# A change to a kernel

A Trainium2 kernel in raw Bass for eight cores. Each change is traced through the code before it is run; then its result is given, and at the end why.

## The inputs

From the reference program:

~~~python
kernel_name = 'mk_recurrent_d4_jaxref_1024_0c06dc'
~~~

The reference program's inputs, by name, type and shape, before any split over the cores:

~~~text
L0_attn_x: float32 [8, 2048, 1024]
L0_attn_W_in: float32 [1024, 4096]
L0_attn_conv_w: float32 [2048, 1, 4]
L0_attn_conv_b: float32 [2048]
L0_attn_W_x: float32 [2048, 96]
L0_attn_W_dt: float32 [64, 2048]
L0_attn_b_dt: float32 [2048]
L0_attn_A_log: float32 [2048, 16]
L0_attn_D: float32 [2048]
L0_attn_W_out: float32 [2048, 1024]
L0_ffn_U1: float32 [1024, 256]
L0_ffn_V1: float32 [256, 4096]
L0_ffn_b1: float32 [4096]
L0_ffn_U2: float32 [4096, 256]
L0_ffn_V2: float32 [256, 1024]
L0_ffn_b2: float32 [1024]
L1_attn_Wq_l: float32 [1024, 1024]
L1_attn_Wk_l: float32 [1024, 1024]
L1_attn_Wv_l: float32 [1024, 1024]
L1_attn_Wo_l: float32 [1024, 1024]
L1_attn_Wq_g: float32 [1024, 1024]
L1_attn_Wk_g: float32 [1024, 1024]
L1_attn_Wv_g: float32 [1024, 1024]
L1_attn_Wo_g: float32 [1024, 1024]
L1_ffn_Wr: float32 [8, 1024]
L1_ffn_We: float32 [8, 1024, 1024]
L2_attn_w_qkv: float32 [3072, 1024]
L2_attn_w_out: float32 [1024, 1024]
L2_ffn_gate_w: float32 [8, 1024]
L2_ffn_w1: float32 [8, 1024, 4096]
L2_ffn_w2: float32 [8, 4096, 1024]
L3_attn_wq: float32 [1024, 1024]
L3_attn_bq: float32 [1024]
L3_attn_wk: float32 [1024, 1024]
L3_attn_bk: float32 [1024]
L3_attn_wv: float32 [1024, 1024]
L3_attn_bv: float32 [1024]
L3_attn_wo: float32 [1024, 1024]
L3_attn_bo: float32 [1024]
L3_ffn_W_r: float32 [1024, 1024]
L3_ffn_W_k: float32 [1024, 1024]
L3_ffn_W_v: float32 [1024, 1024]
L3_ffn_mu_r: float32 [1024]
L3_ffn_mu_k: float32 [1024]
~~~

## The kernel

This version passes the check below. Parts that the changes do not touch are left out, as marked.

~~~python
import numpy as np
from contextlib import ExitStack, contextmanager
import concourse.bass as bass
import concourse.mybir as mybir
from concourse.bass_utils import run_bass_kernel_spmd
F32 = mybir.dt.float32
BF16 = mybir.dt.bfloat16
I32 = mybir.dt.int32
U32 = mybir.dt.uint32
AF = mybir.ActivationFunctionType
ALU = mybir.AluOpType
AX = mybir.AxisListType
D = 1024
T = 2048
# ... lines 15 to 17 left out
NH = 16
HD = 64
NTT = T // 128
class Prog:
# ... lines 22 to 37 left out
    def new_sem(self, name):
        if name not in self.names:
            self.names.add(name)
            self.scopes[-1].append(name)
        return name
# ... lines 43 to 85 left out
    def dma(self, eng, sem, out, in_, *after, slow=False):
        return self.start(eng, sem, lambda e: e.dma_start(
            out=out, in_=in_, allow_slow_non_contiguous=slow), *after)
# ... lines 89 to 97 left out
    def scatter(self, sem, dst_d, idx, in_, *after, last_row=None):
        skip = {} if last_row is None else {"bounds_check": last_row, "oob_is_err": False}
        return self.start("gpsimd", sem, lambda e: e.indirect_dma_start(
            dst_d, bass.IndirectOffsetOnAxis(ap=idx.bitcast(U32), axis=0), in_, None, **skip), *after)
# ... lines 102 to 108 left out
    def mm(self, out, lhsT, rhs, start, stop, *after, tok=False):
        return self.op("tensor", lambda e: e.matmul(out, lhsT, rhs, start=start, stop=stop),
                       *after, tok=tok)
    def tp(self, out, in_, ident, *after, tok=False):
        return self.op("tensor", lambda e: e.transpose(out, in_, ident), *after, tok=tok)
    def act(self, out, in_, func, *after, bias=0.0, scale=1.0):
        return self.op("scalar", lambda e: e.activation(
            out=out, in_=in_, func=func, bias=bias, scale=scale), *after)
# ... lines 117 to 122 left out
    def tt(self, eng, out, in0, in1, op, *after):
        return self.op(eng, lambda e: e.tensor_tensor(
            out=out, in0=in0, in1=in1, op=op), *after)
# ... lines 126 to 128 left out
    def cp(self, eng, out, in_, *after):
        if eng == "scalar":
            return self.act(out, in_, AF.Copy, *after)
        return self.op(eng, lambda e: e.tensor_copy(out=out, in_=in_), *after)
    def ms(self, eng, out, val, *after):
        return self.op(eng, lambda e: e.memset(out, val), *after)
    def rec(self, out, in_, *after):
        return self.op("vector", lambda e: e.reciprocal(out=out, in_=in_), *after)
class Ring:
    def __init__(self, bufs, sems=None):
        self.bufs = bufs
        self.sems = sems
        self.free = [[] for _ in bufs]
        self.i = -1
    def take(self):
        self.i = (self.i + 1) % len(self.bufs)
        return self.i, self.bufs[self.i], self.free[self.i]
    def done(self, i, *toks):
        self.free[i] = list(toks)
def build_program(active=(0, 1, 2, 3)):
    nc = bass.Bass("TRN2", target_bir_lowering=False)
    es = ExitStack()
    def din(name, shape, dtype=F32):
        return nc.dram_tensor(name, shape, dtype, kind="ExternalInput").ap()
    x_in = din("x", [T, D])
    W = {}
# ... lines 155 to 169 left out
    for nm in ("q_l", "k_l", "v_l", "o_l", "q_g", "k_g", "v_g", "o_g"):
# ... lines 171 to 178 left out
    for nm in ("q", "k", "v", "o"):
# ... lines 180 to 186 left out
    for nm, shape, dt in (("k_blk", [128, 128], F32), ("k_low", [128, 128], F32),
                          ("k_bits", [128, 32], I32), ("k_iota", [128, 512], F32),
                          ("k_tok", [128, NTT, 2], F32), ("k_sel2", [2, 2], F32),
                          ("k_selc", [8, 8, 128], F32), ("k_vmask", [128, D], F32),
                          ("k_ltri", [128, 128], F32), ("k_tokid", [128, NTT], I32)):
        W[nm] = din(nm, shape, dt)
    y_out = nc.dram_tensor("y", [T, D], F32, kind="ExternalOutput").ap()
    P = Prog(nc, es)
# ... lines 195 to 205 left out
    def sb(st, name, shape, dt):
        return st.enter_context(nc.sbuf_tensor(name, shape, dt))
    def ps(st, name, n, cols=512, dt=F32):
        return [st.enter_context(nc.psum_tensor(f"{name}{i}", [128, cols], dt))
                for i in range(n)]
    def ring(st, name, n, shape, dt, dma=False):
        bufs = [sb(st, f"{name}{i}", shape, dt) for i in range(n)]
        sems = [P.new_sem(f"{name}{i}") for i in range(n)] if dma else None
        return Ring(bufs, sems)
    def load(rg, eng, src, view=None, extra=()):
        i, buf, free = rg.take()
        dst = buf[:] if view is None else view(buf)
        return i, buf, P.dma(eng, rg.sems[i], dst, src, free, list(extra))
    def ln_tiles(st, tag, x_d, emit_tile, x_tok=()):
# ... lines 220 to 246 left out
        for tt in range(5):
            fetch(tt)
        for tt in range(NTT + 1):
# ... lines 250 to 253 left out
    def ln_transposed(tag, x_d, xnT, x_tok=(), xn_d=None):
        with P.phase() as st:
# ... lines 256 to 260 left out
            def emit_tile(tt, ob, a, release):
# ... lines 262 to 265 left out
                ev = P.cp("scalar", xnT[:, :, tt * 128:(tt + 1) * 128],
# ... lines 267 to 277 left out
    def build_wT(stage, pt, w_rows, dst, engs=("vector", "scalar"), first=()):
        toks = []
        for rb in range(8):
# ... lines 281 to 287 left out
            ev = P.cp(engs[rb % 2], dst[:, :, rb * 128:(rb + 1) * 128],
# ... lines 289 to 294 left out
    def col_load(eng, sem, dst, vec):
        return P.dma(eng, sem, dst, vec.rearrange("(k p) -> p k", p=128), slow=True)
    def norm_ctx(pC, last, cfree, cu, rc, bc, cb, rs_d, out_rows):
        i, cub, free = cu.take()
        a = P.cp("vector", cub[:], pC[0:65, :], last, free)
        cfree[:] = [a]
        r, rcb, rf = rc.take()
        t = P.dma("sync", rc.sems[r], rcb[:].rearrange("p (q k) -> p q k", q=1),
                  cub[64:65, :].rearrange("q (p k) -> q p k", k=8), a, rf)
        yield
        b_ = P.rec(rcb[:], rcb[:], t)
        t2 = P.dma("sync", P.new_sem(rc.sems[r] + "d"),
                   rs_d[r].rearrange("(p k) -> p k", k=8), rcb[:], b_)
        yield
        j, bcb, f2 = bc.take()
        t3 = P.dma("sync", bc.sems[j], bcb[:], bcast_rows(rs_d[r], 1024, 64), t2, f2)
        rc.done(r, t3)
        yield
        m, cbb, f3 = cb.take()
        o = P.tt("gpsimd", cbb[:], cub[0:64, :], bcb[:], ALU.mult, t3, f3)
        cu.done(i, o, t)
        bc.done(j, o)
# ... lines 317 to 322 stand in the diff
                gens.remove(g)
    def layer0_new(x_d, y_d):
        TC = 512
        g_d = nc.dram_tensor("l0_g", [T, D], BF16).ap()
        xc_d = nc.dram_tensor("l0_xc", [DI, T], BF16).ap()
        bc_d = nc.dram_tensor("l0_bc", [2 * DS, T], BF16).ap()
        win_v = W["l0_win"].rearrange("(k p) m -> p k m", p=128)
        with P.phase() as st0:
# ... lines 331 to 335 left out
            for j, nm in ((4, "l0_convb"), (5, "l0_bdt"), (6, "l0_d")):
                P.dma("sync", "l0c", cols[:, :, j:j + 1],
                      W[nm].rearrange("(k p one) -> p k one", p=128, one=1), slow=True)
# ... lines 339 to 364 left out
            with P.phase() as st:
# ... lines 366 to 400 left out
                def gate():
                    for nb in range(4):
                        c0 = nb * 512
# ... lines 404 to 444 left out
                        for t4 in range(4):
# ... lines 446 to 460 left out
                            w = P.dma("sync", gb.sems[gi], g_d[c0 + t4 * 128:c0 + (t4 + 1) * 128, :], gbb[:], a)
# ... lines 462 to 516 left out
                for nb in range(4):
# ... lines 518 to 526 left out
                    w = P.dma("sync", bcs.sems[i], bc_d[:, bs], bb[:], b_)
# ... lines 528 to 536 left out
            with P.phase() as st:
# ... lines 538 to 548 left out
                wo = sb(st, "l0wo", [128, 16, D], BF16)
# ... lines 550 to 569 left out
                cfree = [[] for _ in range(8)]
# ... lines 571 to 591 left out
                def prep(m):
# ... lines 593 to 599 left out
                    i, eb, ef = ea.take()
# ... lines 601 to 651 left out
                def carry_out():
                    c, p, hi, hb, t, a = carries.pop(0)
                    e_ = P.cp("scalar", hst[:, c, 2 * p:2 * p + 2], hb[:, :, TC - 1], t)
# ... lines 655 to 730 left out
                two = []
# ... lines 732 to 740 left out
                for m in range(NM):
# ... lines 742 to 747 left out
                    for p in range(8):
# ... lines 749 to 754 left out
                        hi, hb, hf = hR.take()
# ... lines 756 to 802 left out
    def layer1_new(x_d, y_d):
        NE, CAP, NS = 8, 769, 7
        SL = NS * 128
        xn_d = nc.dram_tensor("l1_xn", [T, D], BF16).ap()
        ctx_d = nc.dram_tensor("l1_ctx", [D, T], BF16).ap()
        tok_d = nc.dram_tensor("l1_tok", [NE * SL, 1], I32).ap()
        eo_d = nc.dram_tensor("l1_eo", [NE * CAP, D], BF16).ap()
        with P.phase() as st1:
            dsti = sb(st1, "l1_dst", [128, NTT, 2], I32)
            dstg = sb(st1, "l1_dsg", [128, NTT, 2], I32)
            wts = sb(st1, "l1_wts", [128, NTT, 2], F32)
            zi = sb(st1, "l1_zi", [128, NE * SL // 128], I32)
            gcb = sb(st1, "l1_gcb", [8, 2, D], BF16)
            selc = sb(st1, "l1_selc", [8, 8, 128], BF16)
            xnT = sb(st1, "l1_xnT", [128, 8, T], BF16)
            P.new_sem("l1z")
            a = P.ms("vector", zi[:], 0)
            P.new_sem("l1y")
# ... lines 821 to 827 stand in the diff
            phA = P.phase()
            stA = phA.__enter__()
            wr = sb(stA, "l1wr", [8, D], BF16)
            io8 = sb(stA, "l1io", [128, 8], F32)
            ltr = sb(stA, "l1ltr", [128, 128], F32)
            toki = sb(stA, "l1tk", [128, NTT], I32)
            wb3 = [sb(stA, f"l1w{n}", [128, 8, D], BF16) for n in "vqk"]
# ... lines 835 to 841 left out
            for n, nm in enumerate(("v", "q", "k")):
                P.new_sem(f"l1w{n}")
                tw3.append(P.dma("gpsimd", f"l1w{n}", wb3[n][:],
                                 W["l1_w" + nm + "_l"].rearrange("(k p) m -> p k m", p=128)))
# ... lines 846 to 848 left out
                    out=mT[:, 0, dc, :], in_=xnT[:, dc, :].rearrange("p (c t) -> p c t", c=8), axis=AX.X))
            with P.phase() as st:
                pS = Ring([st.enter_context(nc.psum_tensor(f"l1S{i}", [128, 1024], F32))
# ... lines 852 to 868 stand in the diff
                i8 = sb(st, "l1i8", [128, NTT, 8], U32)
                fi = sb(st, "l1fi", [128, NTT, 2], F32)
                oh = sb(st, "l1oh", [128, 2, NTT, 8], F32)
# ... lines 872 to 884 left out
                def route():
# ... lines 886 to 955 left out
                    b_ = P.stt(d1[:], d1[:], float(NE * NS), kp[:], ALU.mult, ALU.add, b_, a)
                    b_ = P.tt("vector", d1[:], d1[:], po[:], ALU.add, b_, c)
                    tds = P.cp("vector", dsti[:], d1[:], b_)
                    for tt in range(NTT):
                        for j in range(2):
                            P.scatter("l1s", tok_d, dsti[:, tt, j:j + 1], toki[:, tt:tt + 1],
                                      tds, tz0, tk_, last_row=NE * SL - 1)
                        yield
# ... lines 964 to 970 stand in the diff
                        for kk in range(8):
# ... lines 972 to 979 stand in the diff
                pair = {}
                def project(p):
                    iq, Qb, qfree = Qa.take()
                    ik, Kb, kfree = Ka.take()
                    tq, tk = [], []
                    for n, dst, dfree, tl_ in ((1, Qb, qfree, tq), (2, Kb, kfree, tk)):
                        for nb in range(4):
                            k, pb_, free = pP.take()
                            for kk in range(8):
                                last = P.mm(pb_[:], wb3[n][:, kk, p * 128:(p + 1) * 128],
                                            xnT[:, kk, nb * 512:(nb + 1) * 512],
                                            kk == 0, kk == 7, free, tw3[n], tok=(kk == 7))
                            a = P.cp("vector", dst[:, nb * 512:(nb + 1) * 512], pb_[:], last, dfree)
# ... lines 993 to 997 left out
                tiles = [(h, c2_) for h in range(NH) for c2_ in range(4)]
                ex = {}
                cfree = []
                def emit_S(n):
# ... lines 1002 to 1005 left out
                    for u in range(4):
                        ch, jt = c2_ * 2 + u // 2, u % 2
                        last = P.mm(pb_[:, u * 256:(u + 1) * 256],
                                    Kb[r0:r0 + 64, ch * 256 + jt * 128:ch * 256 + (jt + 1) * 128],
                                    Qb[r0:r0 + 64, ch * 256:(ch + 1) * 256],
                                    True, True, free, tq, tk, tok=(u == 3))
                    i, eb, efree = eR.take()
                    a = P.act(eb[:], pb_[:], AF.Exp, last, efree, scale=0.125)
                    pS.done(k, a)
                    ex[n] = (i, eb, a)
# ... lines 1016 to 1018 left out
                def emit_AV(n):
                    h, c2_ = tiles[n]
                    i, eb, t = ex.pop(n)
# ... lines 1022 to 1034 stand in the diff
                gen = None
                LAG = 2
                for n in range(len(tiles) + LAG):
                    if n < len(tiles):
# ... lines 1039 to 1049 left out
                    step_all(norms)
# ... lines 1051 to 1053 left out
                while norms:
                    step_all(norms)
                P.barrier()
# ... lines 1057 to 1072 stand in the diff
                sT = sb(st, "l1sT", [128, 8, 8], BF16)
                sTf = sb(st, "l1sTf", [128, 8, 8], F32)
                qT = sb(st, "l1gqT", [128, 8, 8], BF16)
# ... lines 1076 to 1089 left out
                gv_d = nc.dram_tensor("l1_gv", [8, D], BF16).ap()
# ... lines 1091 to 1097 left out
                def gather(n):
                    j, gb, gfree = xg.take()
                    gq.append((j, gb, P.gather(xg.sems[j], gb[:], xn_d, ti[:, n:n + 1], gfree, tti)))
                tq_ = []
                def turn():
# ... lines 1103 to 1109 left out
                    ev = P.cp("vector", xb_[:].rearrange("p k t -> p (k t)"), pb_[:], last, free)
                    pt.done(k, ev)
                    tq_.append((i, xb_, ev))
                NT_ = NE * NS
                for n in range(3):
                    gather(n)
                P.new_sem("l1m")
# ... lines 1117 to 1132 stand in the diff
                        yield
                    tm = P.ts("vector", mT[:].rearrange("p a k c -> p (a k c)"),
                              mT[:].rearrange("p a k c -> p (a k c)"), 1.0 / 256, None, ALU.mult, None, tm)
# ... lines 1136 to 1148 left out
                    yield from small(wo, mcb, lambda p_, l: P.tt("vector", sTf[:], p_, mT[:, 0], ALU.add, l, tm), two, tmc)
                    ts_ = out.pop()
# ... lines 1151 to 1220 left out
                    for hf in range(2):
                        k, pb_, free = pg.take()
                        for q4 in range(4):
                            kk = hf * 4 + q4
                            last = P.tp(pb_[0:8, q4 * 128:(q4 + 1) * 128], sTf[:, kk, :], identf[:],
                                        ts_, tid, free, tok=(q4 == 3))
# ... lines 1227 to 1229 left out
                        for kk in range(8):
                            last = P.mm(pb_[0:8, :], cgT[:, kk, :], wg[0][:, kk, hf * 512:(hf + 1) * 512],
# ... lines 1232 to 1235 left out
                        pg.done(k, t2)
                        hs = slice(hf * 512, (hf + 1) * 512)
                        a = P.cp("vector", gcb[:, 0, hs], gcf[:, hs], t2)
# ... lines 1239 to 1244 stand in the diff
                    e_, s7 = divmod(n, NS)
                    if s7 == 0:
                        wi, wb, tw = wq_.pop(0)
# ... lines 1248 to 1254 left out
                    for hf in range(2):
# ... lines 1256 to 1260 left out
                        ev = P.cp("scalar" if hf else "vector", ob[0:rows, hs], pb_[0:rows, :], last, of)
                        po_.done(k, ev)
# ... lines 1263 to 1266 left out
                    w = P.dma("sync", ob_.sems[q], eo_d[e_ * CAP + s7 * 128:e_ * CAP + s7 * 128 + rows, :],
# ... lines 1268 to 1276 left out
            with P.phase() as st:
# ... lines 1278 to 1285 left out
                def back(tt):
                    out = []
                    for j in range(2):
                        i, gb, free = rg.take()
                        out.append((i, gb, P.gather(rg.sems[i], gb[:], eo_d, dstg[:, tt, j:j + 1], free)))
# ... lines 1291 to 1331 left out
    def layer2_new(x_d, y_d):
        NE, KC = 8, 512
        xn_d = nc.dram_tensor("l2_xn", [T, D], BF16).ap()
        ctx_d = nc.dram_tensor("l2_ctx", [D, T], BF16).ap()
        o_d = nc.dram_tensor("l2_o", [T, D], F32).ap()
        tok_d = nc.dram_tensor("l2_tok", [NE * KC + NE * (T + 4), 2], I32).ap()
        with P.phase() as st2:
            lst = sb(st2, "l2_lst", [128, NE * 4, 2], I32)
            idx_i = sb(st2, "l2_idx", [128, NE * 4], I32)
            gat = sb(st2, "l2_gat", [128, NE * 4], F32)
            zer = sb(st2, "l2_zero", [128, D], F32)
            wo = sb(st2, "l2wo", [128, 8, D], BF16)
            to = []
            w1 = ring(st2, "l2w1", 6, [128, 8, 512], BF16, dma=True)
            w1q = []
            def load1(ex, fc):
                i, b_, t = load(w1, "gpsimd", W["l2_w1"][ex].rearrange(
                    "(k p) f -> p k f", p=128)[:, :, fc * 512:(fc + 1) * 512])
                w1q.append((i, b_, t))
            zt = P.ms("gpsimd", zer[:], 0.0)
            P.new_sem("l2z")
            phA = P.phase()
            stA = phA.__enter__()
            xnT = sb(stA, "l2_xnT", [128, 8, T], BF16)
            stage = ring(stA, "l2sg", 4, [128, D], BF16, dma=True)
            gw = sb(stA, "l2gw", [8, D], BF16)
            P.new_sem("l2c")
            tg = P.dma("gpsimd", "l2c", gw[:], W["l2_gw"])
            first = [load(stage, "gpsimd", W["l2_wqkv"][2 * D + 128 * rb:2 * D + 128 * rb + 128, :])
                     for rb in range(4)]
# ... lines 1362 to 1369 stand in the diff
                out=tri[:], in_=tri[:], pattern=[[1, 128]], compare_op=ALU.is_ge,
                fill=0.0, channel_multiplier=-1), ta)
            identf = sb(stA, "l2_idf", [128, 128], F32)
            ta = P.ms("vector", identf[:], 1.0)
# ... lines 1374 to 1376 left out
            probs = sb(stA, "l2_probs", [128, NTT, 8], F32)
            with P.phase() as st:
                pt = Ring(ps(st, "l2pt", 2, 1024, BF16))
                pm = Ring(ps(st, "l2pm", 4))
                pl = Ring(ps(st, "l2pl", 2))
# ... lines 1382 to 1384 left out
                nm = sb(st, "l2nm", [128, NTT], F32)
# ... lines 1386 to 1400 left out
                a = P.op("vector", lambda e: e.reduce_max(out=nm[:], in_=lgp, axis=AX.X), last)
                a = P.tt("vector", lg[:], lgp, nm[:].unsqueeze(2).to_broadcast([128, NTT, 8]),
                         ALU.subtract, a)
                pl.done(k, a)
                a = P.act(lg[:], lg[:], AF.Exp, a)
# ... lines 1406 to 1409 left out
                for tt in range(NTT):
                    for hf in range(2):
                        k, pb_, free = pm.take()
                        for kk in range(8):
# ... lines 1414 to 1421 stand in the diff
                pS = Ring([st.enter_context(nc.psum_tensor(f"l2S{i}", [128, 1024], F32))
                           for i in range(2)])
                pC = st.enter_context(nc.psum_tensor("l2C", [128, 1024], F32))
                pP = Ring(ps(st, "l2P", 2))
                wt = ring(st, "l2wt", 3, [128, 8, 128], BF16)
# ... lines 1427 to 1438 stand in the diff
                bits = sb(st, "l2bits", [128, 32], I32)
                cand = sb(st, "l2cand", [128, 1], I32)
                tmp = sb(st, "l2tmp", [128, 1], I32)
# ... lines 1442 to 1451 left out
                rf = sb(st, "l2rf", [128, 3, NTT, 8], F32)
                dst = sb(st, "l2dst", [128, NTT, 8], I32)
                pay = sb(st, "l2pay", [128, NTT, 8, 2], I32)
# ... lines 1455 to 1462 stand in the diff
                P.dma("sync", "l2d", io8[:], W["k_iota"][:, 0:8])
                tc_ = P.dma("sync", "l2d", toki[:], W["k_tokid"])
                def route():
# ... lines 1466 to 1472 left out
                    P.ms("vector", on[:], 1.0)
                    a = P.ms("vector", cand[:], 0)
# ... lines 1475 to 1532 left out
                    b_ = P.cp("vector", dst[:], rf[:, 1], b_)
                    c = P.ts("vector", ri[:, 0], dst[:], 127, None, ALU.bitwise_and, None, b_)
                    d = P.ts("vector", ri[:, 1], dst[:], 7, None, ALU.logical_shift_right, None, b_)
                    yield
                    c = P.cp("vector", rf[:, 1], ri[:, 0], c, d)
                    d = P.cp("vector", rf[:, 2], ri[:, 1], d)
                    c = P.stt(rf[:, 1], rf[:, 1], 32.0, rf[:, 2], ALU.mult, ALU.add, c, d)
                    d = P.cp("vector", dst[:, :, 0:1], toki[:].unsqueeze(2), tc_, b_)
                    d = P.cp("vector", rf[:, 2], dst[:, :, 0:1].to_broadcast([128, NTT, 8]), c, d)
                    d = P.stt(rf[:, 2], io8[:].unsqueeze(1).to_broadcast([128, NTT, 8]), float(T), rf[:, 2],
                              ALU.mult, ALU.add, d)
                    d = P.stt(rf[:, 2], rf[:, 2], float(NE * KC), rf[:, 0], ALU.add, ALU.mult, d, a)
                    a = P.tt("vector", rf[:, 1], rf[:, 1], rf[:, 2], ALU.add, c, d)
                    a = P.stt(rf[:, 1], io8[:].unsqueeze(1).to_broadcast([128, NTT, 8]), 4.0, rf[:, 1],
                              ALU.mult, ALU.add, a, tc_)
                    tds = P.cp("vector", dst[:], rf[:, 1], a)
                    P.cp("vector", pay[:, :, :, 0], toki[:].unsqueeze(2).to_broadcast([128, NTT, 8]), tc_)
                    tpy = P.cp("vector", pay[:].bitcast(F32)[:, :, :, 1], probs[:], tpr)
# ... lines 1551 to 1562 stand in the diff
                def project(p):
                    iq, Qb, qfree = Qa.take()
                    ik, Kb, kfree = Ka.take()
                    tq, tk = [], []
                    for off, dst, dfree, tl_ in ((0, Qb, qfree, tq), (D, Kb, kfree, tk)):
# ... lines 1568 to 1576 left out
                        ev = P.cp("vector", wtb[:].rearrange("p k m -> p (k m)"), pv, last, wfree)
                        pP.done(k, ev)
                        yield
                        for nb in range(4):
# ... lines 1581 to 1592 left out
                def build_wo():
                    for rb in range(8):
# ... lines 1595 to 1603 left out
                        ev = P.cp("vector", wo[:, :, rb * 128:(rb + 1) * 128],
# ... lines 1605 to 1610 left out
                cfree = []
                def emit_S(n):
                    h, ih, jt = tiles[n]
                    iq, Qb, tq, ik, Kb, tk = pair[h // 2]
                    r0 = (h % 2) * 64
                    c0 = max(0, jt * 128 - ih * 1024)
                    k, pb_, free = pS.take()
                    last = None
                    for b2 in range(2):
                        lo, hi = max(c0, b2 * 512), b2 * 512 + 512
                        if lo >= hi:
                            continue
                        last = P.mm(pb_[:, lo:hi], Kb[r0:r0 + 64, jt * 128:(jt + 1) * 128],
                                    Qb[r0:r0 + 64, ih * 1024 + lo:ih * 1024 + hi],
                                    True, True, free, tq, tk, tok=(b2 == 1))
                    i, eb, efree = eR.take()
                    a = P.act(eb[:, c0:1024], pb_[:, c0:1024], AF.Exp, last, efree, scale=0.125)
                    pS.done(k, a)
                    if jt * 128 >= ih * 1024:
                        a = P.tt("vector", eb[:, c0:c0 + 128], eb[:, c0:c0 + 128], tri[:],
                                 ALU.mult, a, ttri)
                    ex[n] = (i, eb, a, c0)
                    if h % 2 == 1 and ih == 1 and jt == 15:
                        Qa.done(iq, last)
                        Ka.done(ik, last)
                def emit_AV(n):
                    h, ih, jt = tiles[n]
                    i, eb, t, c0 = ex.pop(n)
                    for b2 in range(2):
# ... lines 1640 to 1651 stand in the diff
                gen = None
                rt_ = route()
                LAG = 3
                for n in range(len(tiles) + LAG):
                    if n < len(tiles):
                        h, ih, jt = tiles[n]
                        if h % 2 == 0 and ih == 0 and jt == 0:
                            if gen is not None:
                                for _ in gen:
                                    pass
                            gen = project(h // 2 + 1) if h // 2 + 1 < 8 else build_wo()
                        emit_S(n)
                        if 200 <= n < 206:
                            load1(0, n - 200)
                        if gen is not None and next(gen, "end") == "end":
                            gen = None
                        next(rt_, None)
                    if n >= LAG:
                        emit_AV(n - LAG)
                    step_all(norms)
                for _ in rt_:
                    pass
                while norms:
                    step_all(norms)
                P.barrier()
            phA.__exit__(None, None, None)
            with P.phase() as st:
                pt = Ring(ps(st, "l2xt", 1, 1024, BF16))
                ph = Ring(ps(st, "l2xh", 3))
                po = Ring(ps(st, "l2xo", 4))
                xg = ring(st, "l2xg", 4, [128, D], BF16, dma=True)
                xT = ring(st, "l2xgT", 2, [128, 8, KC], BF16)
                w2 = ring(st, "l2w2", 6, [128, 8, 512], BF16, dma=True)
                hT = sb(st, "l2hT", [128, 32, KC], BF16)
                hfree = []
                ou = ring(st, "l2ou", 6, [128, D], F32, dma=True)
                eb = {}
                def gather(ex):
                    i, xb_, free = xT.take()
                    toks = []
                    for b4 in range(4):
                        j, gb, gfree = xg.take()
                        c = ex * 4 + b4
                        toks.append((j, gb, P.gather(xg.sems[j], gb[:], xn_d, idx_i[:, c:c + 1], gfree)))
                    eb[ex] = (i, xb_, free, toks)
                def turn(ex):
                    i, xb_, free, toks = eb[ex]
                    out = []
                    for b4, (j, gb, tl) in enumerate(toks):
# ... lines 1701 to 1705 left out
                        ev = P.cp("vector", xb_[:, :, b4 * 128:(b4 + 1) * 128],
                                  pb_[:].rearrange("p (k t) -> p k t", k=8), last, free)
                        pt.done(k, ev)
                        out.append(ev)
                    eb[ex] = (i, xb_, out)
                w2q = []
                def load2(ex, hf, fc):
                    i, b_, t = load(w2, "gpsimd", W["l2_w2"][ex].rearrange(
                        "(f p) d -> p f d", p=128)[:, fc * 8:(fc + 1) * 8, hf * 512:(hf + 1) * 512])
                    w2q.append((i, b_, t))
                sc_t = []
                gather(0)
                for c in range(6):
                    load2(0, c // 4, c % 4)
                turn(0)
                for ex in range(NE):
                    i, xb_, tx = eb.pop(ex)
                    hts = []
                    for fc in range(8):
                        wi, wb, tw = w1q.pop(0)
                        for f4 in range(4):
# ... lines 1727 to 1730 left out
                            a = P.act(hT[:, fc * 4 + f4, :], pb_[:], AF.Gelu, last, hfree)
                            ph.done(k, a)
                            hts.append(a)
                        w1.done(wi, last)
                        n1g = ex * 8 + fc + 6
                        if n1g < NE * 8:
                            load1(n1g // 8, n1g % 8)
# ... lines 1738 to 1743 left out
                    for hf in range(2):
                        chunks = []
                        for pr_ in range(2):
# ... lines 1747 to 1764 left out
                            for u in range(2):
# ... lines 1766 to 1772 left out
                                if hf == 1:
                                    prev = list(sc_t) if b4 == 0 else []
                                    c = ex * 4 + b4
                                    w = P.scatter_add(ou.sems[oi], o_d, idx_i[:, c:c + 1], ob[:], a, prev)
# ... lines 1777 to 1784 left out
            with P.phase() as st:
                pm = Ring(ps(st, "l2om", 6))
                cT = sb(st, "l2cT", [128, 8, T], BF16)
                ctk = []
                for nb in range(4):
                    P.new_sem(f"l2ct{nb}")
# ... lines 1791 to 1825 left out
    def layer3_new(x_d, y_d):
        g_d = nc.dram_tensor("l3_g", [T, D], BF16).ap()
        ctx_d = nc.dram_tensor("l3_ctx", [D, T], BF16).ap()
        with P.phase() as st3:
            xnT = sb(st3, "l3_xnT", [128, 8, T], BF16)
            ln_transposed("l3", x_d, xnT)
            V = sb(st3, "l3_V", [128, NTT, NH, 65], BF16)
# ... lines 1833 to 1837 left out
            ones1 = P.ms("gpsimd", V[:, :, :, 64:65].rearrange("p a b c -> p (a b c)"), 1.0)
            with P.phase() as st:
# ... lines 1840 to 1856 left out
                for tt in range(NTT):
                    for hf in range(2):
# ... lines 1859 to 1863 left out
                        ev = P.tt("vector", V[:, tt, hf * 8:hf * 8 + 8, 0:64],
# ... lines 1865 to 1883 left out
                for nb in range(4):
                    c0 = nb * 512
# ... lines 1886 to 1920 left out
                    for t4 in range(4):
                        tt = nb * 4 + t4
                        gi, gb, gfree = g2.take()
                        for hf in range(2):
# ... lines 1925 to 1938 left out
                            j, ob, f3 = o2.take()
# ... lines 1940 to 1950 left out
            wo = xnT[:, 0:4, :].rearrange("p a (b t) -> p (a b) t", b=2)
            to = []
            with P.phase() as st:
                pS = Ring([st.enter_context(nc.psum_tensor(f"l3S{i}", [128, 1024], F32))
                           for i in range(2)])
                pC = st.enter_context(nc.psum_tensor("l3C", [128, 1024], F32))
# ... lines 1957 to 1967 left out
                cu = ring(st, "l3cu", 2, [65, 1024], F32)
                rc = ring(st, "l3rc", 2, [128, 8], F32, dma=True)
                rs_d = nc.dram_tensor("l3_rs", [2, 1024], F32).ap()
# ... lines 1971 to 1982 left out
                def project(pr):
# ... lines 1984 to 2023 left out
                    for u in range(2):
# ... lines 2025 to 2048 left out
                        for v in range(2):
                            rg, n, dst, dfree = bufs[u][v]
                            for l_ in range(2):
                                row = 64 + 2 * v + l_
                                w_ = P.dma("sync", rg.sems[n], dst[row:row + 1, :].rearrange("q (j p) -> q j p", p=128),
# ... lines 2054 to 2162 left out
            with P.phase() as st:
# ... lines 2164 to 2169 left out
                for nb in range(4):
                    P.new_sem(f"l3ct{nb}")
# ... lines 2172 to 2268 left out
~~~

## The check

Each version is built for the chip and then run in the instruction-level simulator with its race detector on. The run must end, and the outputs must be finite and agree with the reference within bounds. A version can fail by a data race, a semaphore race, a deadlock, NaN or inf, wrong values, a read of memory that it has not written, or a refusal by the build. The simulator fills memory that was never written with NaN and refuses most reads of bytes that still belong to an earlier tile. The race detector takes semaphore waits and drains, with what follows from them, as order. Queue order serves between TensorE's matmuls and transposes, except in the row-tile case below; on another engine it does not order a compute instruction's write after an earlier compute instruction's read, whatever the distance. It also counts as data races, when nothing orders them, two engines on one PSUM bank and 32-partition quadrant, reads included; two matmuls from different row tiles of one tiling mode into one bank and quadrant; and two Pool instructions in which different Q7 cores both read or both write the same 16 partitions, the cores being counted from each operand's start partition. A wait on an engine's compute instruction covers its earlier compute instructions. Most reads of SBUF or PSUM bytes last written under another tensor's name are refused, padding included.

## Change 1, to the kernel above

~~~diff
--- before.py
+++ after.py
@@ -317,6 +317,27 @@
         yield
         w = P.dma("sync", cb.sems[m], out_rows, cbb[:], o)
         cb.done(m, w)
+    def v_cols(V, jt, h):
+        return V[:, jt, h // 2, h % 2 * 64:h % 2 * 64 + 128]
+    def v_store(V, tt, hf):
+        return V[:, tt, hf * 4:hf * 4 + 4, :].rearrange("p a (b c) -> p a b c", b=3)[:, :, 0:3:2, :]
+    def norm_act(pC, h, last, cfree, cu, rr, cb, out_rows):
+        c0 = h % 2 * 64
+        i, cub, free = cu.take()
+        a = P.cp("vector", cub[:], pC[:], last, free)
+        cfree[:] = [a]
+        yield
+        j, rb, rf = rr.take()
+        b_ = P.act(rb[c0:c0 + 64, :], cub[64 - c0:128 - c0, :], AF.Ln, a, rf)
+        b_ = P.act(rb[c0:c0 + 64, :], rb[c0:c0 + 64, :], AF.Exp, b_, scale=-1.0)
+        yield
+        m, cbb, f3 = cb.take()
+        o = P.tt("gpsimd", cbb[c0:c0 + 64, :], cub[c0:c0 + 64, :], rb[c0:c0 + 64, :], ALU.mult, b_, f3)
+        cu.done(i, o)
+        rr.done(j, o)
+        yield
+        w = P.dma("sync", cb.sems[m], out_rows, cbb[c0:c0 + 64, :], o)
+        cb.done(m, w)
     def step_all(gens):
         for g in list(gens):
             if next(g, "end") == "end":
@@ -821,7 +842,7 @@
             tz0 = P.dma("sync", "l1z", tok_d.rearrange("(p k) o -> p (k o)", p=128), zi[:], a)
             tz = P.dma("gpsimd", "l1y", selc[:], W["k_selc"])
             mT = sb(st1, "l1_mT", [128, 2, 8, 8], F32)
-            we = ring(st1, "l1we", 2, [128, 8, D], BF16, dma=True)
+            we = ring(st1, "l1we", 1, [128, 8, D], BF16, dma=True)
             wq_ = []
             def load_we(e_):
                 wq_.append(load(we, "gpsimd", W["l1_we"][e_].rearrange("(k p) m -> p k m", p=128)))
@@ -852,17 +873,15 @@
                            for i in range(2)])
                 pC = st.enter_context(nc.psum_tensor("l1C", [128, 1024], F32))
                 pP = Ring(ps(st, "l1P", 2))
-                V = sb(st, "l1_V", [128, NTT, NH, 65], BF16)
+                V = sb(st, "l1_V", [128, NTT, 8, 192], BF16)
                 Qa = ring(st, "l1Q", 2, [128, T], BF16)
                 Ka = ring(st, "l1K", 2, [128, T], BF16)
                 eR = ring(st, "l1e", 3, [128, 1024], BF16)
                 norms = []
-                cu = ring(st, "l1cu_", 3, [65, 1024], F32)
-                rc = ring(st, "l1rc", 3, [128, 8], F32, dma=True)
-                bc = ring(st, "l1bc", 2, [64, 1024], F32, dma=True)
-                cb = ring(st, "l1cb", 2, [64, 1024], BF16, dma=True)
-                rs_d = nc.dram_tensor("l1_rs", [3, 1024], F32).ap()
-                ones1 = P.ms("gpsimd", V[:, :, :, 64:65].rearrange("p a b c -> p (a b c)"), 1.0)
+                cu = ring(st, "l1cu_", 3, [128, 1024], F32)
+                rr = ring(st, "l1rr", 2, [128, 1024], F32)
+                cb = ring(st, "l1cb", 2, [128, 1024], BF16, dma=True)
+                ones1 = P.ms("gpsimd", V[:, :, :, 64:128], 1.0)
                 wrT = sb(st, "l1wrT", [128, 8, 8], BF16)
                 lg = sb(st, "l1lg", [128, NTT, 8], F32)
                 v8 = sb(st, "l1v8", [128, NTT, 8], F32)
@@ -964,7 +983,6 @@
                 rt_ = route()
                 next(rt_)
                 load_we(0)
-                load_we(1)
                 for tt in range(NTT):
                     for hf in range(2):
                         k, pb_, free = pP.take()
@@ -972,8 +990,8 @@
                             last = P.mm(pb_[:], xnT[:, kk, tt * 128:(tt + 1) * 128],
                                         wb3[0][:, kk, hf * 512:(hf + 1) * 512], kk == 0, kk == 7,
                                         free, tw3[0], tok=(kk == 7))
-                        ev = P.cp("scalar", V[:, tt, hf * 8:hf * 8 + 8, 0:64],
-                                  pb_[:].rearrange("p (h e) -> p h e", h=8), last)
+                        ev = P.cp("scalar", v_store(V, tt, hf),
+                                  pb_[:].rearrange("p (a b c) -> p a b c", a=4, b=2), last)
                         pP.done(k, ev)
                         next(rt_, None)
                 tv = ev
@@ -1022,13 +1040,13 @@
                     o = (c2_ % 2) * 512
                     for u in range(4):
                         ch, jt = c2_ * 2 + u // 2, u % 2
-                        last = P.mm(pC[0:65, o + (u // 2) * 256:o + (u // 2 + 1) * 256],
-                                    V[:, ch * 2 + jt, h, :], eb[:, u * 256:(u + 1) * 256],
+                        last = P.mm(pC[:, o + (u // 2) * 256:o + (u // 2 + 1) * 256],
+                                    v_cols(V, ch * 2 + jt, h), eb[:, u * 256:(u + 1) * 256],
                                     jt == 0, jt == 1, t, ones1, tv,
                                     cfree if c2_ % 2 == 0 else None, tok=(u == 3))
                     eR.done(i, last)
                     if c2_ % 2 == 1:
-                        norms.append(norm_ctx(pC, last, cfree, cu, rc, bc, cb, rs_d, ctx_d[
+                        norms.append(norm_act(pC, h, last, cfree, cu, rr, cb, ctx_d[
                             64 * h:64 * h + 64, (c2_ // 2) * 1024:(c2_ // 2 + 1) * 1024]))
                 for _ in project(0):
                     pass
@@ -1057,16 +1075,14 @@
             phA.__exit__(None, None, None)
             cT = sb(st1, "l1_cT", [128, 8, T], BF16)
             wo = sb(st1, "l1_wo", [128, 8, D], BF16)
-            P.new_sem("l1wo")
-            two = P.dma("gpsimd", "l1wo", wo[:], W["l1_wo_l"].rearrange("(k p) m -> p k m", p=128))
             ctk = []
-            for nb in range(4):
-                P.new_sem(f"l1ct{nb}")
-                ctk.append(P.dma("sync", f"l1ct{nb}", cT[:, :, nb * 512:(nb + 1) * 512],
-                                 ctx_d.rearrange("(k p) t -> p k t", p=128)[:, :, nb * 512:(nb + 1) * 512]))
+            two = []
             with P.phase() as st:
                 pt = Ring(ps(st, "l1xt", 2, 1024, BF16))
                 po_ = Ring(ps(st, "l1xo", 4))
+                more = ring(st, "l1wf", 1, [128, 8, D], BF16, dma=True)
+                we = Ring(we.bufs + more.bufs, we.sems + more.sems)
+                we.i = 0
                 pg = Ring(ps(st, "l1pg", 2))
                 wg = [sb(st, f"l1g{n}", [128, 8, D], BF16) for n in "qkv"]
                 mcb = sb(st, "l1mcb", [128, 8, 8], BF16)
@@ -1117,16 +1133,26 @@
                 P.new_sem("l1go")
                 tmk = P.dma("gpsimd", "l1m", msk[:], W["k_vmask"])
                 twg = []
-                for n, nm in enumerate(("q", "k", "v")):
+                P.new_sem("l1wo")
+                for n in range(4):
+                    P.new_sem(f"l1ct{n}")
                     P.new_sem(f"l1g{n}")
-                    twg.append(P.dma("gpsimd", f"l1g{n}", wg[n][:],
-                                     W["l1_w" + nm + "_g"].rearrange("(k p) m -> p k m", p=128)))
                 a = P.ms("vector", identf[:], 1.0)
                 tid = P.op("gpsimd", lambda e: e.affine_select(
                     out=identf[:], in_=identf[:], pattern=[[-1, 128]], compare_op=ALU.is_equal,
                     fill=0.0, channel_multiplier=1), a)
                 tgcs = []
                 def summaries():
+                    for nb in range(4):
+                        ctk.append(P.dma("sync", f"l1ct{nb}", cT[:, :, nb * 512:(nb + 1) * 512],
+                                         ctx_d.rearrange("(k p) t -> p k t", p=128)[:, :, nb * 512:(nb + 1) * 512]))
+                        yield
+                    two.append(P.dma("gpsimd", "l1wo", wo[:], W["l1_wo_l"].rearrange("(k p) m -> p k m", p=128)))
+                    yield
+                    for n, nm in enumerate(("q", "k", "v")):
+                        twg.append(P.dma("gpsimd", f"l1g{n}", wg[n][:],
+                                         W["l1_w" + nm + "_g"].rearrange("(k p) m -> p k m", p=128)))
+                        yield
                     for dc in range(8):
                         tm = P.op("vector", lambda e, dc=dc: e.reduce_sum(
                             out=mT[:, 1, dc, :], in_=cT[:, dc, :].rearrange("p (c t) -> p c t", c=8), axis=AX.X), ctk)
@@ -1239,6 +1265,7 @@
                         tgc = P.tt("vector", gcb[:, 1, hs], gcf[:, hs], gcb[:, 0, hs], ALU.subtract, a)
                         yield
                     tgcs.append(tgc)
+                load_we(1)
                 sm_ = summaries()
                 turn()
                 for n in range(NT_):
@@ -1362,8 +1389,8 @@
             ln_transposed("l2", x_d, xnT, xn_d=xn_d)
             for tt in range(NTT):
                 oz = P.dma("sync", "l2z", o_d[tt * 128:(tt + 1) * 128, :], zer[:], zt)
-            V = sb(stA, "l2_V", [128, NTT, NH, 65], BF16)
-            ones1 = P.ms("gpsimd", V[:, :, :, 64:65].rearrange("p a b c -> p (a b c)"), 1.0)
+            V = sb(stA, "l2_V", [128, NTT, 8, 192], BF16)
+            ones1 = P.ms("gpsimd", V[:, :, :, 64:128], 1.0)
             tri = sb(stA, "l2_tri", [128, 128], BF16)
             ta = P.ms("vector", tri[:], 1.0)
             ttri = P.op("gpsimd", lambda e: e.affine_select(
@@ -1414,8 +1441,9 @@
                             last = P.mm(pb_[:], xnT[:, kk, tt * 128:(tt + 1) * 128],
                                         wv[:, kk, hf * 512:(hf + 1) * 512], kk == 0, kk == 7,
                                         free, tV[hf * 4:hf * 4 + 4], tok=(kk == 7))
-                        ev = P.cp("vector" if hf else "scalar", V[:, tt, hf * 8:hf * 8 + 8, 0:64],
-                                  pb_[:].rearrange("p (h e) -> p h e", h=8), last)
+                        ev = P.cp("vector" if hf else "scalar",
+                                  v_store(V, tt, hf),
+                                  pb_[:].rearrange("p (a b c) -> p a b c", a=4, b=2), last)
                         pm.done(k, ev)
                 P.barrier()
             with P.phase() as st:
@@ -1427,12 +1455,10 @@
                 Qa = ring(st, "l2Q", 2, [128, T], BF16)
                 Ka = ring(st, "l2K", 2, [128, T], BF16)
                 eR = ring(st, "l2e", 6, [128, 1024], BF16)
-                cu = ring(st, "l2cu", 2, [65, 1024], F32)
-                rc = ring(st, "l2rc", 2, [128, 8], F32, dma=True)
-                rs_d = nc.dram_tensor("l2_rs", [2, 1024], F32).ap()
+                cu = ring(st, "l2cu", 2, [128, 1024], F32)
                 norms = []
-                bc = ring(st, "l2bc", 2, [64, 1024], F32, dma=True)
-                cb = ring(st, "l2cb", 2, [64, 1024], BF16, dma=True)
+                rr = ring(st, "l2rr", 2, [128, 1024], F32)
+                cb = ring(st, "l2cb", 2, [128, 1024], BF16, dma=True)
                 pe_ = sb(st, "l2pe", [128, 128], F32)
                 blk = sb(st, "l2blk", [128, 128], F32)
                 low = sb(st, "l2low", [128, 128], F32)
@@ -1455,8 +1481,7 @@
                 io8 = sb(st, "l2io", [128, 8], F32)
                 toki = sb(st, "l2tk", [128, NTT], I32)
                 P.new_sem("l2d")
-                for e_ in range(8):
-                    P.new_sem(f"l2s{e_}")
+                P.new_sem("l2s")
                 P.dma("sync", "l2d", blk[:], W["k_blk"])
                 P.dma("sync", "l2d", low[:], W["k_low"])
                 P.dma("sync", "l2d", bits[:], W["k_bits"])
@@ -1551,12 +1576,12 @@
                     ts_ = []
                     for tt in range(NTT):
                         for e_ in range(NE):
-                            ts_.append(P.scatter(f"l2s{e_}", tok_d, dst[:, tt, e_:e_ + 1], pay[:, tt, e_, :],
-                                                 tds, tpy, ts_[-8:-7]))
+                            ts_.append(P.scatter("l2s", tok_d, dst[:, tt, e_:e_ + 1], pay[:, tt, e_, :],
+                                                 tds, tpy))
                             yield
                     P.new_sem("l2li")
                     t = P.dma("sync", "l2li", lst[:].rearrange("p s v -> p (s v)"),
-                              tok_d[0:NE * KC, :].rearrange("(p s) v -> p (s v)", p=128), ts_[-8:])
+                              tok_d[0:NE * KC, :].rearrange("(p s) v -> p (s v)", p=128), ts_[-1])
                     P.cp("vector", idx_i[:], lst[:, :, 0], t)
                     P.cp("vector", gat[:], lst[:].bitcast(F32)[:, :, 1], t)
                 pair = {}
@@ -1640,12 +1665,12 @@
                         lo, hi = max(c0, b2 * 512), b2 * 512 + 512
                         if lo >= hi:
                             continue
-                        last = P.mm(pC[0:65, lo:hi], V[:, jt, h, :], eb[:, lo:hi],
+                        last = P.mm(pC[:, lo:hi], v_cols(V, jt, h), eb[:, lo:hi],
                                     jt == 0, jt == 8 * ih + 3 + 4 * b2, t, ones1,
                                     cfree if jt == 0 else None, tok=(b2 == 1))
                     eR.done(i, last)
                     if jt == 8 * ih + 7:
-                        norms.append(norm_ctx(pC, last, cfree, cu, rc, bc, cb, rs_d,
+                        norms.append(norm_act(pC, h, last, cfree, cu, rr, cb,
                                               ctx_d[64 * h:64 * h + 64, ih * 1024:(ih + 1) * 1024]))
                 for _ in project(0):
                     pass
~~~

### Trace

1. Hunks in order.
 - New helpers `v_cols`, `v_store`, `norm_act`: a head's V plus 64 columns of ones; normalising through `Ln` then `Exp` on ScalarE.
 - Layer 1: `we` ring 2 to 1.
 - Layer 1 attention: `V` becomes [128, 16, 8, 192] BF16; `cu` [128,1024]; `rc`, `bc`, `rs_d` go; `rr` F32 comes; `cb` has 128 rows; `ones1` memset on 64:128.
 - `load_we(1)` moves; the V evacuation uses `v_store`; AV writes all of `pC`.
 - After `phA`: `more` ring, `we` rebuilt with `we.i = 0`; loads of `cT`, `wo`, `wg` move into `summaries()`.
 - Layer 2: same `V`, `cu`, `rr`, `cb` changes; eight `l2s{e_}` semaphores become one `l2s`; AV uses `norm_act`.

2. Helper layout. Even h: `V[:, jt, h // 2, 0:128]` is 64 value columns and then 64 ones, so `pC` rows 0-63 hold context and 64-127 the sum. `c0 = 0`; `Ln` reads `cub[64:128]` and writes `rb[0:64]`. Odd h: columns 64:192 are ones, then values; the sums are rows 0-63, `c0 = 64`, `Ln` reads `cub[0:64]` and writes `rb[64:128]`. The multiply has all operands at `c0`. exp(-ln s) = 1/s. The mapping closes.

3. `v_store` at tt=0, hf=1: groups 4..7, 192 split 3×64, `0:3:2` takes thirds 0 and 2. Source `p (a b c)` with a=4, b=2 gives c=64. Head 8 = group 4, third 0; head 9 = group 4, third 2. `v_cols` for h=9 reads 64:192 of group 4, which is ones and then third 2. Every byte has a writer: thirds 0 and 2 by the evacuation, third 1 by the memset. Both are awaited in layer 1 through `ones1, tv`; in layer 2 through `ones1` and the `P.barrier()`.

4. `norm_act` in layer 1: is a ring slot reused too early? A generator is appended every second iteration. A copies at n, runs ScalarE at n+1, multiplies at n+2 and calls `cu.done(i, o)`; B copies at n+2 after A in list order. `rr` is taken at n+1 and n+3, released at n+2 and n+4. `o` waits on `b_` (Exp), which waited on Ln, which waited on `a`, so releasing `cub` with `o` also covers the Ln read. `cfree[:] = [a]` is set in the same iteration's `step_all`, before the next `emit_AV`. Closed.

5. Operand legality. ScalarE reads SBUF from partition 64 and writes from 0, 64 partitions wide; lanes are taken from dim 0 of each operand, both at quadrant starts. The Pool multiply touches SBUF only. Odd heads write partitions 64-127 with Q7 cores counted from 64; even heads write 0-63, so two such multiplies never give one 16-partition group to different cores. The full-height `ones1` memset is ordered before them through TensorE, VectorE and ScalarE. Other Pool instructions inside the left-out part of `route` cannot be judged.

6. PSUM. `pC` is 1024 F32, two banks; AV now covers all four quadrants. `start` at `jt == 0` clears a bank only after the previous pair in that bank has finished (u=0,1 then u=2,3). The copy reads both banks after `last`; the next matmul there waits on `cfree`. Closed.

7. Layer 1 `we`. With one slot, `load_we(0)` takes slot 0. The rebuilt ring has `we.i = 0`, so `load_we(1)` takes slot 1, whose `free` is empty. The new `Ring` drops slot 0's list, but nothing had read it; its next take is slot 0 again after the expert loop's release, whose lines are left out. `two`, `ctk`, `twg` are lists filled before the generator's compute steps read them. Closed on the printed lines.

8. Layer 2 scatters. 16×8 = 128 scatters each add 16 to `l2s`, total 2048. `ts_[-1]` waits for the full total, which no partial set of increments can meet. Scatters of different experts up to seven apart were already unordered, and the destinations are computed as distinct rows. No fault shown.

9. Layer 1 space in the attention phase. Per partition, `V` goes from 16·16·65·2 = 33280 to 16·8·192·2 = 49152, +15872. `we` gives back 8·1024·2 = 16384 and `rc` gives 96. `cu`, `cb` and `bc`/`rr` keep the same bytes per partition, since a tile with fewer rows still reserves all 128. Net −608: it fits as before.

10. Layer 2 space: what pays for +15872 there? No buffer shrinks except `rc` (64 bytes). Add up the printed buffers live in the attention phase.
 st2: `lst` 256, `idx_i` 128, `gat` 128, `zer` 4096, `wo` 16384, `w1` 6·8192 = 49152. Sum 70144.
 stA: `xnT` 32768, `stage` 4·2048 = 8192, `gw` 2048, `V` 49152, `tri` 256, `identf` 512, `probs` 512. Sum 93440; running 163584.
 st: `wt` 3·2048 = 6144, `Qa` 8192, `Ka` 8192, `eR` 6·2048 = 12288, `cu` 2·4096 = 8192, `rr` 8192, `cb` 2·2048 = 4096. Sum 55296; running 218880.
 Small ones: `pe_`, `blk`, `low` 1536, `bits` 128, `rf` 1536, `dst` 512, `pay` 1024, `io8` 32, `toki` 64: 4832. Running 223712, without the left-out buffers.

11. Limit. The Trainium skill's SBUF page gives 224 KiB active less 16 KiB of descriptor scratch, about 208 KiB = 212992 bytes. The printed total exceeds it by 10720 bytes. The earlier version had 223712 − 15872 + 64 = 207904 from the same list, under the limit by 5088. Could something be freed first? `phA.__exit__` comes after the attention phase, and `w1` in `st2` is used until the expert loop, so all of these are live together. The `ln_transposed` and V-projection phases are closed and are not counted. Nothing closes this.

12. Weighing. The arithmetic of the new normalisation, the ring timing, the single scatter semaphore and layer 1's space all close. Layer 2's attention phase asks for at least 223712 bytes per partition against 212992, which is met on allocation and does not depend on any schedule. The forecast is that the build refuses the kernel for lack of SBUF space in layer 2's attention phase, at the `rr`/`cb` rings or the tiles near them.

Verdict before the run: the build refuses it (chance of passing: 6 in 100).

### Result

The version was refused by the build.

~~~text
AssertionError: ran out of SBUF while allocating tensor l2rr1 (dt.float32[128, 1024]); need 4096B, have 1856B (base=227488, top=229344)
  line 2235, in build_program: layers[n](x_d, y_d)
  line 1460, in layer2_new: rr = ring(st, "l2rr", 2, [128, 1024], F32)
  line 212, in ring: bufs = [sb(st, f"{name}{i}", shape, dt) for i in range(n)]
  line 207, in sb: return st.enter_context(nc.sbuf_tensor(name, shape, dt))
~~~

## Trying a fix

Steps 10 and 11 found this: `l2rr1` needs 4096 bytes and has 1856, because the wider `V` adds 15872 while `rc` returns 64. A repair must free the net 15808; two of six 8192-byte `l2w1` slots give 16384, with prefetch distance cut equally.

~~~diff
--- before.py
+++ after.py
@@ -1370,5 +1370,5 @@
             wo = sb(st2, "l2wo", [128, 8, D], BF16)
             to = []
-            w1 = ring(st2, "l2w1", 6, [128, 8, 512], BF16, dma=True)
+            w1 = ring(st2, "l2w1", 4, [128, 8, 512], BF16, dma=True)
             w1q = []
             def load1(ex, fc):
@@ -1687,5 +1687,5 @@
                             gen = project(h // 2 + 1) if h // 2 + 1 < 8 else build_wo()
                         emit_S(n)
-                        if 200 <= n < 206:
+                        if 200 <= n < 204:
                             load1(0, n - 200)
                         if gen is not None and next(gen, "end") == "end":
@@ -1758,5 +1758,5 @@
                             hts.append(a)
                         w1.done(wi, last)
-                        n1g = ex * 8 + fc + 6
+                        n1g = ex * 8 + fc + 4
                         if n1g < NE * 8:
                             load1(n1g // 8, n1g % 8)
~~~

Layer 2's attention phase ends 576 bytes below the version that passed, whatever the left-out buffers hold. Four early loads fill the four slots; each later load follows `w1.done(wi, last)` and takes that same slot, so 4 + 60 loads serve the 64 chunks in order. The risk is what the refusal hid: the unchained `l2s` scatters and the Pool multiplies starting at partition 64, which left-out lines could upset. Chance of passing: 77 in 100.

The patched version failed with a data race.

~~~text
RaceCondition: Serialization hazard (Pool instruction with Q7 core 4 reading SBUF partitions 64-79 then Pool instruction with Q7 core 0 reading SBUF partitions 64-79): the earlier instruction completes at semaphore $114 >= 544 and engine Pool has only waited for $114 >= 32 when the current instruction issues; two Q7 cores both reading, or both writing, the same 16 SBUF partitions at the same time can corrupt data and hang the Pool engine (seen on trn2 hardware). Make the Pool engine wait for the earlier instruction's completion before it issues the current one.
Earlier instruction:
[cut]
~~~

### A second try, on top of the first

The first fault is gone: the build now allocates `l2rr1`, and a race that the refusal hid shows. In the message core 4 reads partitions 64-79 for a full-height Pool instruction, then core 0 reads them. Cores count from the operand's start, so core 0 there means a start at 64. The printed Pool instruction that starts there is the odd-head multiply of `norm_act`, with `c0 = 64`; `norm_ctx` always started at 0. Step 5 compared multiplies only with each other and `ones1`. The message is cut before it names the earlier instruction; the gap 544 - 32 = 512 equals layer 1's 32 scatters at 16, so likely the last `l1s` scatter reading `dsti`. Layer 2's `l2s` scatters interleave with its attention tiles. Moving odd multiplies to VectorE, in the shared helper, mends both layers without waits on scatters.

~~~diff
--- before.py
+++ after.py
@@ -333,5 +333,5 @@
         yield
         m, cbb, f3 = cb.take()
-        o = P.tt("gpsimd", cbb[c0:c0 + 64, :], cub[c0:c0 + 64, :], rb[c0:c0 + 64, :], ALU.mult, b_, f3)
+        o = P.tt("vector" if c0 else "gpsimd", cbb[c0:c0 + 64, :], cub[c0:c0 + 64, :], rb[c0:c0 + 64, :], ALU.mult, b_, f3)
         cu.done(i, o)
         rr.done(j, o)
~~~

Pool multiplies now start at partition 0 only, where their cores match those of full-height instructions. On VectorE both inputs start in one quadrant, and token `o` still releases `cu` and `rr` and precedes the store. The multiply waits only on work emitted earlier, so no cycle of waits arises, and no space is added. The remaining risk is a fault not yet reached, above all layer 2's `l2s` scatters without their former chain. Chance of passing: 77 in 100.

The patched version passed the check.

The run confirms the space and, for the check, the cores: it cures both faults in the check; the patched version was not run on a chip. It does not identify the earlier Pool instruction: the `l1s` scatter was inferred from a count, and left-out lines may hold others. The first try's "must free the net 15808" is too strict: that amount is enough, since it brings back the total that fitted, but nothing shows that it is needed. From `l2rr1` on, the printed tiles lack 13032 - 1856 = 11176 bytes, plus whatever left-out tiles allocated after it take. The patch gives up two `l2w1` prefetch slots and the odd heads' multiply on Pool. No run tested the second edit alone.

## Why change 1 failed

Two rules matter: the first decides the refusal, the second the race that the refusal hid. Everything allocated in open phases shares one partition budget, so a wider tile must fit in the room that is left, or be paid for, in each layer; before the change, the 65-column form of `V` left room. And Pool cores are counted from the operand's start, so a half-height operand that starts midway meets full-height ones on other cores, which is a hazard where both read or both write the same 16 partitions and Pool has neither waited for them nor drained; `norm_ctx` was protected by starting at partition 0.

On a chip. The build refuses this version, so no program exists and nothing reaches a chip.

The trace in hindsight. Steps 10 and 11 decided the refusal. Recounted, the sums 70144, 93440, 55296, 4832 and 223712 hold, though step 10 leaves out the printed `cand` and `tmp`. Step 11's limit of 212992 is not what the message prints: the top is 229344, and 223712 alone would lie under it. The printed tiles up to `l2rr0` make 210688, so 16800 bytes of the base are unlisted, likely the 16384-byte scratch plus 416.

Step 5 is right that two multiplies do not clash, but its comparison stopped too early. It left `route` open as unjudgeable and did not weigh the full-height scatters that are printed there; the race that the refusal hid lay between an odd-head multiply and a full-height Pool instruction.

To carry over. When a tile that lives through a phase is widened, add up in bytes everything live beside it in each layer that gets the change. A trade that pays for it in one layer, as the smaller `we` ring does in layer 1, may have no counterpart in the other. When a Pool operand's start partition moves, compare its cores with those of every Pool instruction that may still be running, not only with its own kind.
